# A change to a kernel

A Trainium2 kernel in raw Bass. Each change is traced through the code before it is run; then its result is given, and at the end why.

## The inputs

From the reference program:

~~~python
kernel_name = 'mk_audio_tower_d1_tok_audfeat256_r4_86b171'
~~~

The reference program's inputs, by name, type and shape:

~~~text
x: float32 [16, 750, 64]
L0_tok_score_proj: float32 [64, 1]
L0_attn_qkv_w: float32 [64, 192]
L0_attn_qkv_b: float32 [192]
L0_attn_proj_w: float32 [64, 64]
L0_attn_proj_b: float32 [64]
L0_attn_rpb_table: float32 [127, 8]
L0_ffn_Wq_pk: float32 [64, 512]
L0_ffn_pk_keys: float32 [2, 64, 8, 32]
L0_ffn_Wq: float32 [64, 512]
L0_ffn_keys_table: float32 [32768, 64]
L0_ffn_values_table: float32 [32768, 64]
L0_ffn_Wo: float32 [512, 64]
~~~

## The kernel

This version passes the check below. Parts that the changes do not touch are left out, as marked.

~~~python
BATCH, TOKENS, PICKED, DIM, HEADS = 16, 750, 375, 64, 8
TP = 125
NT = PICKED // TP
XT = TOKENS // TP
DH = DIM // HEADS
LAST_REL = 126
KEYS, KEY_DIM, TOPK = 64, 32, 16
CAND = sum(17 // (i + 1) for i in range(17))
PER_HEAD = KEYS * KEYS // 128
COMBOS = 4
TIE = 1e-37
# ... lines 12 to 18 stand in the diff
UNITS = len(FETCHED) * NT
# ... lines 20 to 31 stand in the diff
    s = [("G", ("score_mul",), 1.), ("V", ("score",), .5), ("A", ("eneg",), .25), ("T", ("rowbc",), .66, ("score",)),
         ("V", ("den",), .1, ("eneg",)), ("V", ("gate",), .1), ("G", ("xg",), .8)]
# ... lines 34 to 63 left out
def topk_steps(g):
    s = [("T", ("qpk", g, p), .63) for p in range(2)] + [("A", ("qpk", g, p), .36, ("qpk", g, p)) for p in range(2)]
    for it in range(NT):
        s += [("T", ("sim", g, it), .86, ("qpk", g, 1))] + [("A", ("sim", g, it), .48)]
    ordered = [2 * hh + q for hh in LOCAL[g] for q in range(2)]
    n = len(LOCAL[g])
    def first_half(it):
# ... lines 71 to 79 stand in the diff
            s += first_half(it + 1)
# ... lines 81 to 94 stand in the diff
    s += [("T", ("knt", h), .35), ("A", ("knt", h), .36)]
    if h % 2 == 0:
# ... lines 97 to 100 left out
    s += [("T", ("pv2", h), 1.31), ("V", ("rz2", h), .17), ("V", ("o2", h), .27)]
    if h % 2:
# ... lines 103 to 115 stand in the diff
FRONT = select_steps()
PARTS = [0] + [[step[1] for step in FRONT].index(("q", g)) for g in range(2)] + [len(FRONT)]
# ... lines 118 to 120 left out
BACK = [("G", ("keep_xn2",), .45), ("G", ("keep_h2",), .45)] + [x for h in range(HEADS) for x in head_steps(h)]
def order(steps, engine):
    return [step[1] for step in steps if step[0] == engine]
SEQ = {thread: {e: order(steps, e) for e in "TVAG"} for thread, steps in (("front", FRONT), ("top", TOP), ("back", BACK), ("fetch", FETCH))}
COUNT = {(t, e): {name: i + 1 for i, name in enumerate(SEQ[t][e])} for t in SEQ for e in "TVAG"}
DENSE = {"A": .472, "V": .464}
LAG = {"T": .2, "A": .14, "V": .14, "G": .15}
LANDING = 2.5
AHEAD = 10
# ... lines 130 to 142 stand in the diff
    if thread == "front":
        return {("q", 1): [("top", ("sim", 1, 2), -1)], ("q", 0): [("top", ("sim", 0, 2), -1)], ("xnt", 2): [("top", ("qpk", 1, 1), -1), ("back", ("keep_xn2",), -1)],
                ("h2",): [("back", ("keep_h2",), -1)]}.get(name, [])
    if thread == "back":
        if name[0] == "kvt" or (name[0] == "knt" and name[1] in FETCHED):
            h = name[1]
            bank = ("o2", h - 1) if h % 2 else ("acc", (h // 2 - 1) % 4)
            return [("back", bank, -(h == 0)), ("dense", ("kv_copy", SUMMED.index(h)), 0) if h in SUMMED else ("fetch", ("kvg", UNIT.index((h, NT - 1))), 0)]
# ... lines 151 to 172 stand in the diff
def lanes_of(kind):
    lanes = [("combo", n // NC, combo_steps(n), max(8 * n - 14, 0), 8 * n - 4) for n in range(1, NC + (kind != "last"))]
    lanes += [("fetch", 0, FETCH_LATE, *FETCH_SLOTS[0])]
    if kind != "first":
        lanes += [("back", -1, head_steps(6), 0, 16), ("back", -1, head_steps(7), 17, 33)]
    lanes += [("back", 0, BACK[:1], 15, 17), ("back", 0, BACK[1:2], 44, 48)]
    lanes += [("back", 0, head_steps(h), *BACK_SLOTS[h]) for h in range(6)]
    lanes += [("top", 0, topk_steps(1), *TOP_SLOTS[1])]
# ... lines 181 to 184 left out
    if kind != "last":
        lanes += [("top", 1, topk_steps(0), *TOP_SLOTS[0]), ("fetch", 1, FETCH_EARLY, *FETCH_SLOTS[1])]
# ... lines 187 to 196 stand in the diff
    queue = {}
    last_of = {}
    for thread, batch, steps, first, last in lanes:
# ... lines 200 to 206 left out
    end = {}
    free = dict.fromkeys("TVAG", 0.)
# ... lines 209 to 211 left out
    def finished(step):
        if len(step) == 4:
            return end.get(step)
        thread, name, batch = step
# ... lines 216 to 219 left out
        return end.get(last_of[step]) if step in last_of else 0.
# ... lines 221 to 237 left out
    while any(at_dense[e] < SLOTS for e in "TVA") or any(head[k] < len(queue[k]) for k in queue):
        best = None
        for e in "TVAG":
            options = []
            slot = at_dense[e if e != "G" else "T"] - 1
            for key in queue:
                if key[1] != e or head[key] >= len(queue[key]):
                    continue
                name, cost, target, after_, batch = queue[key][head[key]]
# ... lines 247 to 276 left out
            if choice and (best is None or choice[0] < best[0]):
                best = (*choice, e)
        if best is None:
# ... lines 280 to 283 left out
            best = min(waiting, key=lambda w: w[0])
        start, key, e = best
        if key == "dense":
            u = at_dense[e]
            if e == "T":
                done = start + .16
                end["T", u] = done + LAG["T"]
                if u >= 2:
                    done = max(done, end["V", u - 2], end["kv_copy", u // PER_HEAD - 1] if u % PER_HEAD == 2 else 0.) + .63
                end["T", "sums", u] = done + LAG["T"]
            elif e == "A" and u % PER_HEAD == 2 and ("kv_copy", u // PER_HEAD - 1) not in end:
                done = start + .37
                end["kv_copy", u // PER_HEAD - 1] = done + LAG["A"]
            else:
                done = start + DENSE[e]
# ... lines 299 to 301 left out
        else:
            name, cost, target, after_, batch = queue[key][head[key]]
# ... lines 304 to 310 stand in the diff
            if told is not None:
                told.append((thread, e, name, slot, target, start))
        free[e] = done
# ... lines 314 to 316 left out
def build_kernel(nc, x, score_proj, qkv_w, qkv_b, proj_w, proj_b, rpb, wq_pk, pk_keys, wq, kv_table, wo, out):
# ... lines 318 to 320 left out
    F32, F16, BF16 = mybir.dt.float32, mybir.dt.float16, mybir.dt.bfloat16
    ALU, ACT, AX = mybir.AluOpType, mybir.ActivationFunctionType, mybir.AxisListType
    with ExitStack() as ctx:
        def sb(name, shape, dt=F32):
            return ctx.enter_context(nc.sbuf_tensor(name, shape, dt))
        def sem(name):
            return ctx.enter_context(nc.semaphore(name))
        table = sb("table", [128, len(SUMMED), COMBOS, 8, 2 * DIM])
        sel = sb("sel", [128, 8, 128], F16)
        ident = sb("ident", [128, 128])
# ... lines 331 to 345 left out
        hankel = sb("hankel", [TP, HEADS, 126])
        rel_tab = sb("rel_tab", [127, HEADS])
# ... lines 348 to 354 stand in the diff
        hot = attn[0:TP, :].rearrange("p (t r) -> p t r", t=XT)
        q_hi, qT, k_hi, kT = (attn[:, 0:750].bitcast(F16)[:, i * PICKED:(i + 1) * PICKED] for i in range(4))
        prob = attn[0:TP, 750:1500].rearrange("p (n r) -> p n r", n=2)
# ... lines 358 to 365 stand in the diff
        xnT = sb("xnT", [65, PICKED])
        vtok = sb("vtok", [TP, NT, HEADS, 2, DH], F16)
# ... lines 368 to 376 left out
        left = sb("left", [TP, 8, KEYS])
        top = sb("top", [TP, NT, 8, 17])
        cand = sb("cand", [TP, 4, CAND])
        best = sb("best", [TP, NT, 4, 17])
        cut = sb("cut", [TP, 3, NT * 4])
        wk = sb("wk", [TP, NT * 4, TOPK])
        wke = sb("wke", [TP, 2, NT * 4, TOPK])
        zk = sb("zk", [TP, NT * 4])
        rzk = sb("rzk", [TP, 2, NT * 4])
# ... lines 386 to 400 left out
        o2T = knT
        result = sb("result", [TP, NT, DIM])
# ... lines 403 to 431 stand in the diff
        kv_copied = sem("kv_copied")
        x_loaded, stored = sem("x_loaded"), sem("stored")
        weights_loaded, bias_loaded, hankel_loaded = sem("weights_loaded"), sem("bias_loaded"), sem("hankel_loaded")
        table_loaded = [sem(f"table_loaded{i}") for i in range(len(SUMMED))]
# ... lines 436 to 442 stand in the diff
            if isinstance(value, int) and value <= 0:
                return
            eng.wait_ge(s, value)
        def wait_alone(eng, s, value):
            if not isinstance(value, int):
                value = eng.to_reg(value)
                eng.wait_ge(const_pool, CONSTS)
            wait(eng, s, value)
        def after_alone(eng, thread, engine, *step, b):
            wait_alone(eng, *reached(thread, engine, *step, b=b))
        def after(eng, thread, engine, *step, b):
            wait(eng, *reached(thread, engine, *step, b=b))
        def load_table(eng, h, s):
            rows = kv_table[h * 4096:(h + 1) * 4096, :].rearrange("(g b ah a t) c -> a g b ah (t c)", g=2, b=32, ah=2, a=4, t=8)
            for a in range(4):
                for g in range(2):
# ... lines 459 to 465 stand in the diff
            return kv if h in SUMMED else kvg[:, FETCHED.index(h)]
        def score_halves(gr, it):
# ... lines 468 to 475 left out
        first_batch, last_batch = 0, BATCH - 1
        def side(kind, slot, engine, steps, b):
            for thread, e, name, ahead in TL[kind][slot]:
                if e == engine:
                    steps[thread, name[0]](b + ahead, *name[1:])
        def prologue(engine, steps):
# ... lines 482 to 492 stand in the diff
            with eng.Fori(1, last_batch - 1) as b:
                dense_batch(engine, steps, dense, "mid", b)
# ... lines 495 to 504 left out
        def _(sp):
# ... lines 506 to 537 left out
            def batch(kind, b):
# ... lines 539 to 551 left out
        def _(pool):
# ... lines 553 to 556 left out
            def made(ins):
                n[0] += 1
                ins.then_inc(const_pool, 1)
                pool.wait_ge(const_pool, n[0])
# ... lines 561 to 582 left out
            for r in (64, 96):
                v = sel[r:r + 32].rearrange("p t (a b) -> p t a b", a=4)
# ... lines 585 to 590 stand in the diff
            for r in range(1, TOPK):
                made(g.memset(row_starts[:, r:r + 1], float(ROW_STARTS[r])))
# ... lines 593 to 615 left out
            CAND_ROWS = [(0, 1, 17), (1, 1, 8), (2, 1, 5), (3, 1, 4), (4, 1, 3), (5, 3, 2), (8, 9, 1)]
            def cand_(b, gr, it, r):
# ... lines 618 to 620 left out
                at = sum(a * c for _, a, c in CAND_ROWS[:r])
# ... lines 622 to 633 left out
                g.tensor_tensor(v, v, o, ALU.add).then_inc(done["top", "G"], 1)
# ... lines 635 to 637 left out
                g.tensor_scalar(v, v, -60000.0, None, ALU.max).then_inc(done["top", "G"], 1)
# ... lines 639 to 641 left out
            def combo(b, n):
                h, c = SUMMED[n // COMBOS], n % COMBOS
                gk, ah = c // 2, c % 2
                pool.wait_ge(*reached("top", "A", "keep_hi", h // 4, NT - 1, b=b))
                wait_alone(pool, combo_done["T"], b * NC + n - 1)
                cols = sims[:, h // 4, :, h % 4].rearrange("p t q k -> p t (q k)").bitcast(F16).rearrange("p t (q g k s) -> p t (q g) s k", q=2, g=2, s=2)
                cols = cols[:, :, gk:2 + ah + 1:2 + ah - gk, :, :]
                g.tensor_copy(quarter[:, n % 2].rearrange("p t (q s k) -> p t q s k", q=2, s=2), cols).then_inc(combo_done["G"], 1)
            def keep_xn2(b):
                pool.wait_ge(*reached("front", "A", "xnt", 2, b=b))
                after_alone(pool, "back", "T", "q2", 3, b=b - 1)
                g.tensor_copy(xn2k[:, :], xn2[:, :]).then_inc(done["back", "G"], 1)
            def rows_(b, n, k):
# ... lines 655 to 666 stand in the diff
                g.tensor_copy(result[:, :, :], h2[:, :, :]).then_inc(done["back", "G"], 1)
            run(pool, "G", {("front", "score_mul"): score_mul, ("front", "xg"): xg_, ("front", "hot"): hot_, ("front", "sq"): sq_, ("top", "cand"): cand_,
# ... lines 669 to 672 left out
        def _(pe):
            mm, tr = nc.tensor.matmul, nc.tensor.transpose
# ... lines 675 to 721 left out
            def pv(gr, n):
                hh, it = n // NT, n % NT
                at = 384 + it * 32 + hh % 2 * 2 * DH
# ... lines 725 to 730 left out
            def qk(b, gr, n):
                hh, it = n // NT, n % NT
# ... lines 733 to 739 left out
                k0 = 32 * hh
# ... lines 741 to 780 left out
            def sim(b, gr, it):
                pe.wait_ge(*reached("top", "A", "qpk", gr, 1, b=b))
                if it == 2:
                    pe.wait_ge(*reached("top", "A", "sim", gr, 0, b=b))
# ... lines 785 to 788 left out
                              w_keys[:, p * 2 + gr].rearrange("p h k -> p (h k)"), start=True, stop=True)
                last.then_inc(tT, 1)
# ... lines 791 to 802 stand in the diff
            def out_mm(b, u):
                i, tile = u // PER_HEAD, u % PER_HEAD
                c, a8 = tile // 8, tile % 8
                if tile == 0:
                    wait(pe, kv_copied, b * len(SUMMED) + i)
                    if isinstance(b, int) and b == 0:
                        pe.wait_ge(table_loaded[i], N_TABLE)
                pe.wait_ge(pair_weights, b * SLOTS + u + 1)
                t = table[:, i, c, a8, :]
                mm(kv_bank[:, 0:PICKED], t, weight[:, u % 4, :], start=(tile == 0), stop=(tile == PER_HEAD - 1)).then_inc(pair_sums, 1)
# ... lines 813 to 822 stand in the diff
                elif not isinstance(b, int) or b > 0:
                    out_mm(b - 1, SLOTS - 2 + u)
# ... lines 825 to 839 stand in the diff
                elif h == 0:
# ... lines 841 to 843 left out
            def kvt(b, h):
                i = SUMMED.index(h)
                wait(pe, kv_copied, b * len(SUMMED) + i + 1)
# ... lines 847 to 850 left out
            def knt(b, h):
# ... lines 852 to 858 stand in the diff
                last.then_inc(bT, 1)
            def q2(b, j):
                pe.wait_ge(*reached("back", "A", "knt", 2 * j, b=b))
                pe.wait_ge(*reached("back", "G", "keep_xn2", b=b))
                mm(back_bank[:, 0:PICKED], w_q2[:, j * 128:j * 128 + 128], xn2k[:, :], start=True, stop=True).then_inc(bT, 1)
            def qk2(b, h, r):
# ... lines 865 to 871 left out
                rows = slice(64 * (h % 2), 64 * (h % 2) + 64)
# ... lines 873 to 882 left out
            def pv2(b, h):
# ... lines 884 to 899 left out
                last.then_inc(bT, 1)
# ... lines 901 to 907 stand in the diff
        def _(act):
            fA, tA, bA = (done[thread, "A"] for thread in ("front", "top", "back"))
            def copy(out, in_, s, scale=1.0):
                nc.scalar.activation(out, in_, ACT.Copy, scale=scale).then_inc(s, 1)
            act.wait_ge(const_pe, 2)
            act.wait_ge(zeroed, 2)
            for q in range(2):
                for gr in range(2):
                    for hh in range(4):
                        at = (q * 2 + gr) * 64
# ... lines 918 to 946 left out
            def p(b, gr, n):
# ... lines 948 to 950 left out
                hh, it = n // NT, n % NT
# ... lines 952 to 964 left out
            def sim(b, gr, it):
# ... lines 966 to 969 left out
            def hi(b, gr, it):
# ... lines 971 to 976 left out
            def keep_hi(b, gr, it):
                act.wait_ge(*reached("top", "G", "lo", gr, it, b=b))
                copy(score_halves(gr, it)[:, :, :, 0], hi_scores(gr), tA)
            def wexp(b, gr, it):
# ... lines 981 to 983 left out
            def combo(b, n):
# ... lines 985 to 987 left out
            def dense(b, u):
# ... lines 989 to 992 left out
                act.wait_ge(pair_scores, b * SLOTS + u + 1)
                nc.scalar.activation(weight[:, u % 4, :], score_bank(u)[:, 0:PICKED], ACT.Exp, bias=shift[:, :]).then_inc(pair_exps, 1)
            def kv_copy(b, i):
                act.wait_ge(pair_sums, b * SLOTS + (i + 1) * PER_HEAD)
                if i >= 2:
                    act.wait_ge(*reached("back", "T", "kvt", SUMMED[i - 2], b=b))
                else:
                    before = len(SUMMED) - 1 - (len(SUMMED) - 1 - i) % 2
                    after(act, "back", "T", "kvt", SUMMED[before], b=b - 1)
# ... lines 1002 to 1024 stand in the diff
                copy(knT[r, :], back_bank[r, 0:PICKED], bA)
# ... lines 1026 to 1038 left out
                act.wait_ge(*reached("back", "T", "o2t", j, b=b))
                copy(o2T[:, :], back_bank[:, 0:PICKED], bA)
# ... lines 1041 to 1047 stand in the diff
            V = nc.vector
            fV, tV, bV = (done[thread, "V"] for thread in ("front", "top", "back"))
            dve.wait_ge(const_pe, 1)
            dve.wait_ge(const_pool, CONSTS)
# ... lines 1052 to 1054 left out
            V.tensor_scalar(ext[:, 123:250], fa[0:HEADS, 0:127], ext0, -1.0, ALU.subtract, ALU.mult).then_inc(const_dve, 2)
# ... lines 1056 to 1077 left out
            def rank_(b, t, part):
# ... lines 1079 to 1082 left out
                at, lag = part * 375, (5 - t) * TP
# ... lines 1084 to 1090 left out
            def rows(i):
# ... lines 1092 to 1140 left out
            def o1_(b, gr, pair):
# ... lines 1142 to 1144 left out
                at = gr * 32 + pair * 2 * DH
# ... lines 1146 to 1158 left out
            def idx_a(b, gr, it, q):
                at = 2 * LOCAL[gr].index(q // 2) + q % 2
# ... lines 1161 to 1163 left out
            def idx_b(b, gr, it, q):
                at = 2 * LOCAL[gr].index(q // 2) + q % 2
# ... lines 1166 to 1168 left out
            def pos_a(b, gr, it, q):
                at = LOCAL[gr].index(q)
# ... lines 1171 to 1173 left out
            def pos_b(b, gr, it, q):
                at = LOCAL[gr].index(q)
# ... lines 1176 to 1178 left out
            def cut_a(b, gr, it, q):
                if q == 0:
                    after_alone(dve, "top", "V", "max_a", gr, it, 7, b=b)
                V.match_replace(left[:, q, :], top[:, it, q, 0:8], group(gr, it, q), -3e38).then_inc(tV, 1)
            def max_b(b, gr, it, q):
                if q == 0:
                    after_alone(dve, "top", "V", "cut_a", gr, it, 7, b=b)
                V.max(top[:, it, q, 8:16], left[:, q, :]).then_inc(tV, 1)
            def cut_b(b, gr, it, q):
                if q == 0:
# ... lines 1189 to 1196 stand in the diff
                V.max(best[:, it, q, 0:8], cand[:, q, :]).then_inc(tV, 1)
            def ccut_a(b, gr, it, q):
                if q == 0:
                    after_alone(dve, "top", "V", "cmax_a", gr, it, 3, b=b)
                V.match_replace(cand[:, q, :], best[:, it, q, 0:8], cand[:, q, :], -3e38).then_inc(tV, 1)
            def cmax_b(b, gr, it, q):
                if q == 0:
                    after_alone(dve, "top", "V", "ccut_a", gr, it, 3, b=b)
                V.max(best[:, it, q, 8:16], cand[:, q, :]).then_inc(tV, 1)
            def ccut_b(b, gr, it, q):
                if q == 0:
# ... lines 1208 to 1215 stand in the diff
                return slice(4 * it, 4 * it + 4)
            def mid(b, gr, it):
                dve.wait_ge(*reached("top", "V", "cmax_c", gr, it, b=b))
                V.tensor_tensor(cut[:, 0, heads_of(it)], best2[:, heads_of(it), 15], best2[:, heads_of(it), 16], ALU.add).then_inc(tV, 1)
            def floor(b, gr, it):
                V.tensor_scalar(cut[:, 1, heads_of(it)], best2[:, heads_of(it), 0], -SPAN, None, ALU.add).then_inc(tV, 1)
            def thr(b, gr, it):
                dve.wait_ge(*reached("top", "V", "floor", gr, it, b=b))
                V.scalar_tensor_tensor(out=cut[:, 2, heads_of(it)], in0=cut[:, 0, heads_of(it)], scalar=0.5, in1=cut[:, 1, heads_of(it)],
                                       op0=ALU.mult, op1=ALU.max).then_inc(tV, 1)
            def off1(b, gr, it):
                after(dve, "top", "G", "shift", 1 - gr, it, b=b - (gr == 0))
                V.tensor_scalar(off[:, heads_of(it), 0], top2[:, heads_of(it), 0, 0], -1.0, None, ALU.mult).then_inc(tV, 1)
            def off0(b, gr, it):
# ... lines 1230 to 1266 left out
            def col_ge(b, gr, it):
                dve.wait_ge(*reached("top", "V", "mark", gr, it, b=b))
                V.tensor_tensor(grid(gr), over_ranks(gr, mark[:, 0:len(LOCAL[gr])]), constant(gr, col_marks[:, :]), ALU.is_ge).then_inc(tV, 1)
            def col_mul(b, gr, it):
                dve.wait_ge(*reached("top", "V", "col_ge", gr, it, b=b))
                V.tensor_tensor(grid(gr), grid(gr), over_picks(gr, keys[:, 0:len(LOCAL[gr]), 1, :]), ALU.mult).then_inc(tV, 1)
            def col_sum(b, gr, it):
                dve.wait_ge(*reached("top", "V", "col_mul", gr, it, b=b))
                V.tensor_reduce(sums[:, 0:len(LOCAL[gr])], grid(gr), AX.X, ALU.add).then_inc(tV, 1)
# ... lines 1276 to 1282 stand in the diff
                V.tensor_tensor(wk[:, heads_of(it), :], best2[:, heads_of(it), 0:16], cut[:, 2, heads_of(it)].unsqueeze(2).broadcast_to([TP, 4, TOPK]),
                                ALU.subtract).then_inc(tV, 1)
            def zk_(b, gr, it):
                dve.wait_ge(*reached("top", "A", "wexp", gr, it, b=b))
                V.tensor_reduce(zk[:, heads_of(it)], wke[:, gr, heads_of(it)], AX.X, ALU.add).then_inc(tV, 1)
# ... lines 1288 to 1295 stand in the diff
                                       op0=ALU.is_ge, op1=ALU.mult).then_inc(pair_weights, 1)
            def kvn(b, h):
                dve.wait_ge(*reached("back", "T", "kvt", h, b=b))
                dve.wait_ge(*reached("top", "V", "rzk", h // 4, NT - 1, b=b))
# ... lines 1300 to 1302 left out
                V.tensor_tensor(kv[:, :, :], back_bank[0:TP, 0:NT * 128].rearrange("p (t c) -> p t c", t=NT), r, ALU.mult).then_inc(bV, 1)
# ... lines 1304 to 1318 left out
            def acc(b, j):
# ... lines 1320 to 1322 left out
            run(dve, "V", {("front", "score"): score_, ("front", "den"): den_, ("front", "gate"): gate_,
# ... lines 1324 to 1329 left out
                           ("top", "row_mul"): row_mul, ("top", "row_sum"): row_sum, ("top", "mark"): mark_, ("top", "col_ge"): col_ge,
                           ("top", "col_mul"): col_mul, ("top", "col_sum"): col_sum, ("top", "index"): index, ("top", "cut_a"): cut_a, ("top", "max_b"): max_b, ("top", "cut_b"): cut_b,
# ... lines 1332 to 1338 stand in the diff
        'L0_ffn_Wq_pk', 'L0_ffn_pk_keys', 'L0_ffn_Wq', 'kv_table', 'L0_ffn_Wo']
_OUTS = [((16, 375, 64), 'float32')]
# ... lines 1341 to 1360 left out
~~~

## The check

Each version is built for the chip and then run in the instruction-level simulator with its race detector on. The run must end, and the outputs must be finite and agree with the reference within bounds. A version can fail by a data race, a semaphore race, a deadlock, NaN or inf, wrong values, a read of memory that it has not written, or a refusal by the build. The simulator fills memory that was never written with NaN and refuses most reads of bytes that still belong to an earlier tile.

## Change 1, to the kernel above

~~~diff
--- before.py
+++ after.py
@@ -12,7 +12,7 @@
 SPAN = 100.0
 SHIFT = SPAN / 2
 BIG = 1e30
-FETCHED = (1, 3, 7)
+FETCHED = (3, 7)
 SUMMED = tuple(h for h in range(HEADS) if h not in FETCHED)
 SLOTS = PER_HEAD * len(SUMMED)
 NC = COMBOS * len(SUMMED)
@@ -20,12 +20,9 @@
 LOCAL = [[h % 4 for h in FETCHED if h // 4 == g] for g in range(2)]
 HELD = [sum(h // 4 == g for h in SUMMED) for g in range(2)]
 ROW_STARTS = [sum(17 // (i + 1) for i in range(r)) for r in range(TOPK)]
-UNIT = [(h, it) for g in range(2) for it in range(NT) for h in FETCHED if h // 4 == g]
-EARLY = 4
-TURN = (-5, -4, -2, 0, 3, 5, 7, 9, 11)
-def turn_of(n):
-    at = TURN[n] + (NC if n < EARLY else 0)
-    return at // NC, at
+UNIT = [(h, it) for h in FETCHED for it in range(NT)]
+EARLY = 2
+HALF = TOPK // 2
 def last_unit(g):
     return max(n for n in range(UNITS) if UNIT[n][0] // 4 == g)
 def select_steps():
@@ -71,9 +68,10 @@
         return ([("V", ("max_a", g, it, q), .134, ("sim", g, it)) for q in range(8)] + [("V", ("idx_a", g, it, q), .203) for q in ordered] +
                 [("V", ("cut_a", g, it, q), .195) for q in range(8)])
     s += first_half(0)
+    kept = [q for q in range(8) if q // 2 not in LOCAL[g]]
     for it in range(NT):
         s += [("V", ("max_b", g, it, q), .134) for q in range(8)] + [("V", ("idx_b", g, it, q), .203) for q in ordered]
-        s += [("V", ("cut_b", g, it, q), .195) for q in range(8)] + [("V", ("max_c", g, it), .6)]
+        s += [("V", ("cut_b", g, it, q), .195) for q in kept] + [("V", ("max_c", g, it), .46)]
         s += [("G", ("cand", g, it, i), .19) for i in range(7)]
         s += [("V", ("delta", g, it), .12, ("max_c", g, it)), ("V", ("row_key", g, it), .12), ("V", ("col_key", g, it), .1)]
         if it + 1 < NT:
@@ -81,14 +79,14 @@
         s += [("V", ("cmax_a", g, it, q), .122, ("cand", g, it, 6)) for q in range(4)] + [("V", ("pos_a", g, it, q), .19) for q in LOCAL[g]]
         s += [("V", ("ccut_a", g, it, q), .182) for q in range(4)]
         s += [("V", ("cmax_b", g, it, q), .122) for q in range(4)] + [("V", ("pos_b", g, it, q), .19) for q in LOCAL[g]]
-        s += [("V", ("ccut_b", g, it, q), .182) for q in range(4)] + [("V", ("cmax_c", g, it), .28)]
+        s += [("V", ("ccut_b", g, it, q), .182) for q in range(4) if q not in LOCAL[g]] + [("V", ("cmax_c", g, it), .22)]
         s += [("V", (what, g, it), .11) for what in ("mid", "floor", "thr", "off1", "off0", "diff")]
         s += [("G", ("shift", g, it), .275 * HELD[g], ("off0", g, it)), ("G", ("clamp", g, it), .275 * HELD[g]), ("A", ("hi", g, it), .11 * HELD[g]),
               ("G", ("lo", g, it), .32 * HELD[g]), ("A", ("keep_hi", g, it), .17 * HELD[g]), ("A", ("wexp", g, it), .25, ("diff", g, it))]
         whole, half = .07 + .267 * n, .07 + .15 * n
         s += [("V", ("row_ge", g, it), whole, ("diff", g, it)), ("V", ("row_mul", g, it), half), ("V", ("row_sum", g, it), whole), ("V", ("mark", g, it), .12),
               ("V", ("col_ge", g, it), whole), ("V", ("col_mul", g, it), half), ("V", ("col_sum", g, it), whole), ("V", ("index", g, it), .1)]
-        s += [("V", ("zk", g, it), .15, ("wexp", g, it)), ("V", ("rzk", g, it), .1)]
+        s += [("V", ("zk", g, it), .15, ("wexp", g, it)), ("V", ("rzk", g, it), .1), ("V", ("wnorm", g, it), .1)]
     return s
 def head_steps(h):
     s = [("T", ("kvt", h), .35), ("V", ("kvn", h), .5)] if h in SUMMED else []
@@ -103,13 +101,12 @@
         s += [("T", ("o2t", h // 2), .33), ("A", ("o2t", h // 2), .36), ("T", ("wo", h // 2), .65), ("V", ("acc", h // 2), .27)]
     return s
 def unit_steps(n):
-    s = [("G", ("rows", n, k), ROW_US, *((("wsum", n - 2, TOPK - 4),) if k == 0 else ())) for k in range(TOPK)]
-    s += [("A", ("diag", n, k), .58, *((("wsum", n - 1, TOPK - 4),) if k == 0 else ())) for k in range(0, TOPK, 2)]
-    s += [("T", ("wsum", n, k), .88, *((("diag", n, TOPK - 2), ("rows", n, TOPK - 1), ("kvg", n - 1)) if k == 0 else ())) for k in range(0, TOPK, 4)]
-    return s + [("A", ("kvg", n), .25)]
+    s = [("G", ("rows", n, k), ROW_US, *((("rows", n, k - 1),) if k else ())) for k in range(TOPK)]
+    s += [("V", ("weigh", n, k), .2, ("rows", n, k // HALF * HALF + HALF - 1)) for k in range(TOPK)]
+    return s + [("V", ("kvg", n), .2)]
 def combo_steps(n):
     return [("G", ("combo", n), .46), ("T", ("combo_T", n), .3), ("A", ("combo_A", n), .36)]
-ROW_US = 1.24
+ROW_US = 1.5
 FETCH_EARLY = [x for n in range(EARLY) for x in unit_steps(n)]
 FETCH_LATE = [x for n in range(EARLY, UNITS) for x in unit_steps(n)]
 FETCH = FETCH_EARLY + FETCH_LATE
@@ -130,13 +127,10 @@
 LATE = {"T": 0, "A": 3, "V": 1}
 def needs(thread, name):
     if thread == "top":
-        if name[0] in ("wexp", "rzk", "index"):
-            g = name[1]
-            if name[0] == "wexp":
-                return [("fetch", ("diag", last_unit(g), TOPK - 2), -1)]
-            if name[0] == "index":
-                return [("fetch", ("wsum", last_unit(g), TOPK - 4), -1)]
-            return [("fetch", ("kvg", last_unit(g)), -1), ("back", ("kvn", max(h for h in SUMMED if h // 4 == g)), -1)]
+        if name[0] == "index":
+            return [("fetch", ("kvg", UNIT.index((4 * name[1] + LOCAL[name[1]][0], name[2]))), -1)]
+        if name[0] == "rzk":
+            return [("back", ("kvn", max(h for h in SUMMED if h // 4 == name[1])), -1)]
         if name[0] == "sim" and name[2] == 0:
             return [("combo", ("combo", COMBOS * (HELD[0] if name[1] == 0 else HELD[0] + HELD[1]) - 1), -1)]
         return {("qpk", 0, 0): [("front", ("xnt", 2), 0), ("front", ("v_lo",), 1)], ("qpk", 1, 0): [("front", ("o1", 0, 1), 1)]}.get(name, [])
@@ -151,22 +145,17 @@
         return {("keep_xn2",): [("back", ("q2", 3), -1)], ("keep_h2",): [("back", ("acc", 3), -1)], ("q2", 0): [("back", ("keep_xn2",), 0)],
                 ("acc", 0): [("back", ("keep_h2",), 0)]}.get(name, [])
     if thread == "fetch":
-        if name[0] == "rows" and name[2] == 0:
-            return [("top", ("index", UNIT[name[1]][0] // 4, UNIT[name[1]][1]), 0)]
-        if name[0] == "wsum" and name[2] == 0:
-            later, at = turn_of(name[1])
-            return [("combo", ("combo_A", at), later - (name[1] < EARLY))]
-        if name[0] == "diag" and name[2] == 0:
-            return [("top", ("wexp", UNIT[name[1]][0] // 4, UNIT[name[1]][1]), 0)]
-        if name[0] == "kvg":
-            return [("top", ("rzk", UNIT[name[1]][0] // 4, UNIT[name[1]][1]), 0)]
+        n, k = name[1], name[2] if len(name) > 2 else 0
+        if name[0] == "rows" and k % HALF == 0:
+            free = [("fetch", ("weigh", (n - 1) % UNITS, k + HALF - 1), -(n == 0))]
+            return free + [("top", ("index", UNIT[n][0] // 4, UNIT[n][1]), 0)] * (k == 0)
+        if name[0] == "weigh" and k == 0:
+            return [("top", ("wnorm", UNIT[n][0] // 4, UNIT[n][1]), 0)] + [("back", ("pv2", UNIT[n][0]), -1)] * (UNIT[n][1] == 0)
     if thread == "combo":
         if name[0] == "combo":
             return [("combo", ("combo_T", name[1] - 2), -(name[1] % NC < 2)), ("top", ("keep_hi", SUMMED[name[1] % NC // COMBOS] // 4, NT - 1), 0)]
         if name[0] == "combo_T":
-            units = [n for n in range(UNITS) if turn_of(n)[1] + 1 == name[1]]
-            return ([("combo", ("combo_A", name[1] - 1), -(name[1] % NC == 0))] +
-                    [("fetch", ("kvg", n), (n < EARLY) - name[1] // NC) for n in units])
+            return [("combo", ("combo_A", name[1] - 1), -(name[1] % NC == 0))]
         if name[0] == "combo_A":
             return [("dense", 8 * name[1] - 9, 0)]
     return []
@@ -187,10 +176,10 @@
     if kind in ("first", "mid"):
         lanes += [("front", 2, front_part(1), *FRONT_SLOTS[1])]
     return lanes
-BACK_SLOTS = ((34, 50), (50, 66), (66, 82), (82, 98), (98, 126), (130, SLOTS - 2))
-FRONT_SLOTS = ((54, 76), (77, SLOTS - 2), (4, 48))
-TOP_SLOTS = ((50, 142), (0, 52))
-FETCH_SLOTS = ((0, 92), (84, SLOTS - 3))
+BACK_SLOTS = ((34, 64), (66, 96), (98, 113), (114, 129), (130, 160), (162, SLOTS - 2))
+FRONT_SLOTS = ((82, 104), (105, SLOTS - 2), (4, 76))
+TOP_SLOTS = ((80, 174), (0, 80))
+FETCH_SLOTS = ((2, 116), (118, SLOTS - 3))
 def timeline_of(kind, told=None):
     lanes = lanes_of(kind)
     line = [[] for _ in range(SLOTS)]
@@ -304,7 +293,7 @@
             head[key] += 1
             done = start + cost
             busy[e] += cost
-            end[key[0], e, name, batch] = done + (LAG[e] if name[0] != "rows" else LANDING if name[2] == TOPK - 1 else 0.)
+            end[key[0], e, name, batch] = done + (LAG[e] if name[0] != "rows" else LANDING if name[2] % HALF == HALF - 1 else 0.)
             slot = max(at_dense[e if e != "G" else "T"] - 1, 0)
             thread = key[0]
             line[slot].append((thread, e, ("combo", name[1] % NC) if thread == "combo" else name, batch))
@@ -348,7 +337,6 @@
         xin = sb("xin", [TP, XT, DIM])
         xw = sb("xw", [TP, XT, DIM])
         xg = xw
-        junk = sb("junk", [TP, TOKENS], BF16)
         small = sb("small", [TP, 64])
         score, eneg, den, gate, rank = (small[:, 6 * i:6 * i + 6] for i in range(5))
         attn = sb("attn", [128, 2250])
@@ -358,8 +346,9 @@
         probT = attn[0:TP, 1500:2250].bitcast(F16).rearrange("p (n s r) -> p n s r", n=2, s=2)
         h1 = sb("h1", [TP, NT, DIM])
         h2 = sb("h2", [TP, NT, DIM])
-        cen = sb("cen", [TP, NT, DIM])
-        sq = sb("sq", [TP, NT, DIM])
+        norms = sb("norms", [TP, 2, NT, DIM])
+        cen, sq = norms[:, 0], norms[:, 1]
+        junk = norms[:, :, :, :].rearrange("p n t f -> p (n t f)").bitcast(BF16)
         xn = sb("xn", [TP, NT, DIM])
         stat = sb("stat", [TP, 5, NT])
         half = sb("half", [TP, NT])
@@ -403,29 +392,29 @@
         shift = sb("shift", [128, 1])
         ext = kvT[0:HEADS, 0, 0:250]
         U32 = mybir.dt.uint32
-        order_u = sb("order_u", [TP, 4, 1 + TOPK], U32)
-        pos_u = sb("pos_u", [TP, 2, TOPK], U32)
-        delta = sb("delta", [TP, 2, 2, TOPK])
-        keys = sb("keys", [TP, 2, 2, TOPK], F16)
-        grids = sb("grids", [TP, 2 * TOPK * TOPK], F16)
-        sums = sb("sums", [TP, 2, TOPK])
-        mark = sb("mark", [TP, 2, TOPK])
+        order_u = sb("order_u", [TP, 2, 1 + TOPK], U32)
+        pos_u = sb("pos_u", [TP, 1, TOPK], U32)
+        delta = sb("delta", [TP, 1, 2, TOPK])
+        keys = sb("keys", [TP, 1, 2, TOPK], F16)
+        grids = sb("grids", [TP, TOPK * TOPK], F16)
+        sums = sb("sums", [TP, 1, TOPK])
+        mark = sb("mark", [TP, 1, TOPK])
         row_starts = sb("row_starts", [TP, TOPK])
         col_marks = sb("col_marks", [TP, TOPK])
         row_consts = sb("row_consts", [TP, TOPK])
         col_consts = sb("col_consts", [TP, len(FETCHED), TOPK])
         row_index = sb("row_index", [TP, len(FETCHED), NT, TOPK], U32)
-        rows = sb("rows", [TP, 2, TOPK, 2 * DIM])
-        diag = sb("diag", [TP, TOPK, TP])
+        picked_rows = sb("picked_rows", [TP, TOPK, 2 * DIM])
+        wkn = sb("wkn", [TP, len(FETCHED), NT, TOPK])
+        odd_sum = sb("odd_sum", [TP, 2 * DIM])
         kvg = sb("kvg", [TP, len(FETCHED), NT, 2 * DIM])
         banks = [ctx.enter_context(nc.psum_tensor(f"bank{i}", [128, 512], F32)) for i in range(8)]
         s_bank, kv_bank, fa, fb, combo_bank, back_bank = banks[0:3], banks[3], banks[4], banks[5], banks[6], banks[7]
         fa2 = [fa, fb]
         def score_bank(u):
-            return s_bank[1 if u == SLOTS - 1 else u % 3]
-        sum_bank = combo_bank[0:TP, 384:512]
+            return s_bank[u % 3]
         done = {(t, e): sem(f"{t}_{e}") for t in ("front", "top", "back") for e in "TVAG"}
-        done["fetch", "A"], done["fetch", "T"] = sem("fetch_A"), sem("fetch_T")
+        done["fetch", "V"] = sem("fetch_V")
         rows_landed = [sem("rows_landed0"), sem("rows_landed1")]
         combo_done = {e: sem(f"combo_{e}") for e in "GTA"}
         pair_scores, pair_exps, pair_weights, pair_sums = sem("pair_scores"), sem("pair_exps"), sem("pair_weights"), sem("pair_sums")
@@ -436,7 +425,7 @@
         const_pool, zeroed, const_dve, const_pe, const_act = sem("const_pool"), sem("zeroed"), sem("const_dve"), sem("const_pe"), sem("const_act")
         const_dve0 = sem("const_dve0")
         heads_scaled, split_ready = sem("heads_scaled"), sem("split_ready")
-        CONSTS = 23 + 5 + 2 * (TOPK - 1) + len(FETCHED)
+        CONSTS = 23 + 7 + 2 * (TOPK - 1) + len(FETCHED)
         def reached(thread, engine, *step, b):
             return done[thread, engine], b * len(SEQ[thread][engine]) + COUNT[thread, engine][step]
         def wait(eng, s, value):
@@ -459,7 +448,7 @@
                     eng.dma_start(table[32 * a:32 * a + 32, SUMMED.index(h), 2 * g:2 * g + 2].rearrange("p ah t c -> p ah (t c)"),
                                   rows[a, g]).then_inc(s, 16)
         def summed_of(gr):
-            return slice(0, 3) if gr else slice(0, 4, 2)
+            return slice(0, 3)
         def tile_scores(gr, it):
             return sims[:, gr, it, summed_of(gr)].rearrange("p h q k -> p h (q k)")
         def kv_of(h):
@@ -482,11 +471,10 @@
             for thread, part, b in (("front", FRONT, 0), ("front", front_part(0), 1), ("top", topk_steps(0), 0), ("front", front_part(1), 1)):
                 for name in order(part, engine):
                     steps[thread, name[0]](b, *name[1:])
-            for n in range(EARLY):
-                if n == TURN.index(0) and engine in "GTA":
-                    steps["combo", "combo"](0, 0)
-                for name in order(unit_steps(n), engine):
-                    steps["fetch", name[0]](0, *name[1:])
+            for name in order(FETCH_EARLY, engine):
+                steps["fetch", name[0]](0, *name[1:])
+            if engine in "GTA":
+                steps["combo", "combo"](0, 0)
         def run(eng, engine, steps, dense, flush, start=None):
             prologue(engine, steps)
             dense_batch(engine, steps, dense, "first", first_batch)
@@ -585,6 +573,8 @@
                 made(g.affine_select(out=v, in_=v, compare_op=ALU.not_equal, fill=1.0, base=0,
                                      pattern=[[-1, 8], [-8, 4], [0, 32]], channel_multiplier=1))
             made(g.memset(order_u[:, :, :], 0))
+            made(g.memset(top[:, :, 6:8, 16:17], -3e38))
+            made(g.memset(best[:, :, 3:4, 16:17], -3e38))
             made(g.iota(col_marks[:, :], [[KEYS, TOPK]], base=0, channel_multiplier=0, allow_small_or_imprecise_dtypes=True))
             made(g.memset(row_starts[:, :], 0.0))
             made(g.memset(row_consts[:, :], 0.0))
@@ -655,12 +645,10 @@
                 h, it = UNIT[n]
                 if k == 0:
                     after_alone(pool, "top", "V", "index", h // 4, it, b=b)
-                    if n >= 2:
-                        after_alone(pool, "fetch", "T", "wsum", n - 2, TOPK - 4, b=b)
-                    else:
-                        after_alone(pool, "fetch", "T", "wsum", UNITS - 1 - (UNITS - 1 - n) % 2, TOPK - 4, b=b - 1)
-                g.indirect_dma_start(out=rows[:, n % 2, k, :], out_offset=None, in_=kv_table[:, :],
-                                     in_offset=bass.IndirectOffsetOnAxis(ap=row_index[:, FETCHED.index(h), it, k:k + 1], axis=0)).then_inc(rows_landed[n % 2], 16)
+                if k % HALF == 0:
+                    after_alone(pool, "fetch", "V", "weigh", (n - 1) % UNITS, k + HALF - 1, b=b - (n == 0))
+                g.indirect_dma_start(out=picked_rows[:, k, :], out_offset=None, in_=kv_table[:, :],
+                                     in_offset=bass.IndirectOffsetOnAxis(ap=row_index[:, FETCHED.index(h), it, k:k + 1], axis=0)).then_inc(rows_landed[k // HALF], 16)
             def keep_h2(b):
                 pool.wait_ge(*reached("front", "V", "h2", b=b))
                 wait_alone(pool, stored, b * 16)
@@ -791,12 +779,6 @@
             def combo(b, n):
                 wait(pe, combo_done["G"], b * NC + n + 1)
                 wait(pe, combo_done["A"], b * NC + n)
-                if isinstance(b, int) and b == n == 0:
-                    pe.wait_ge(*reached("fetch", "A", "kvg", TURN.index(0) - 1, b=b))
-                if n - 1 in TURN:
-                    pe.wait_ge(*reached("fetch", "A", "kvg", TURN.index(n - 1), b=b))
-                elif n - 1 - NC in TURN and (not isinstance(b, int) or b < last_batch):
-                    pe.wait_ge(*reached("fetch", "A", "kvg", TURN.index(n - 1 - NC), b=b + 1))
                 for it in range(NT):
                     last = mm(combo_bank[:, it * TP:it * TP + TP], quarter[:, n % 2, it, :], ident16[0:TP, 0:TP], start=True, stop=True)
                 last.then_inc(combo_done["T"], 1)
@@ -813,10 +795,6 @@
             def dense(b, u):
                 if u % 8 == 0:
                     pe.wait_ge(combo_done["A"], b * NC + u // 8 + 1)
-                if u == SLOTS - 1:
-                    pe.wait_ge(pair_weights, b * SLOTS + SLOTS - 2)
-                elif u == 1:
-                    wait(pe, pair_weights, b * SLOTS)
                 mm(score_bank(u)[:, 0:PICKED], sel[:, u % 8, :], halves[:, u // 8 % 2, :], start=True, stop=True).then_inc(pair_scores, 1)
                 if u >= 2:
                     out_mm(b, u - 2)
@@ -825,15 +803,6 @@
             def flush(b):
                 out_mm(b, SLOTS - 2)
                 out_mm(b, SLOTS - 1)
-            def wsum(b, n, k0):
-                if k0 == 0:
-                    wait(pe, rows_landed[n % 2], 16 * TOPK * (b * ((UNITS + 1 - n % 2) // 2) + n // 2 + 1))
-                    pe.wait_ge(*reached("fetch", "A", "diag", n, TOPK - 2, b=b))
-                    after(pe, "fetch", "A", "kvg", (n - 1) % UNITS, b=b - (n == 0))
-                    wait(pe, combo_done["A"], b * NC + TURN[n] + 1)
-                for k in range(k0, k0 + 4):
-                    last = mm(sum_bank, diag[:, k, :], rows[:, n % 2, k, :], start=(k == 0), stop=(k == TOPK - 1))
-                last.then_inc(done["fetch", "T"], 1)
             def bank_free(b, h):
                 if h % 2 == 0 and h > 0:
                     pe.wait_ge(*reached("back", "V", "acc", h // 2 - 1, b=b))
@@ -852,7 +821,7 @@
                 if h in SUMMED:
                     pe.wait_ge(*reached("back", "V", "kvn", h, b=b))
                 else:
-                    pe.wait_ge(*reached("fetch", "A", "kvg", UNIT.index((h, NT - 1)), b=b))
+                    pe.wait_ge(*reached("fetch", "V", "kvg", UNIT.index((h, NT - 1)), b=b))
                     bank_free(b, h)
                 for it in range(NT):
                     last = tr(back_bank[:, it * TP:it * TP + TP], kv_of(h)[:, it, :], ident[0:TP, 0:TP])
@@ -901,7 +870,7 @@
             run(pe, "T", {("front", "rowbc"): rowbc, ("front", "pick"): pick, ("front", "xnt"): xnt, ("front", "v"): v,
                           ("front", "q"): qk_proj(0, fa), ("front", "k"): qk_proj(1, fb), ("front", "qk"): qk, ("front", "pt"): pt,
                           ("front", "pv_end"): pv_end, ("front", "o1t"): o1t, ("front", "proj"): proj, ("top", "qpk"): qpk,
-                          ("top", "sim"): sim, ("combo", "combo"): combo, ("fetch", "wsum"): wsum, ("back", "kvt"): kvt, ("back", "knt"): knt,
+                          ("top", "sim"): sim, ("combo", "combo"): combo, ("back", "kvt"): kvt, ("back", "knt"): knt,
                           ("back", "q2"): q2, ("back", "qk2"): qk2, ("back", "pt2"): pt2, ("back", "pv2"): pv2,
                           ("back", "o2t"): o2t, ("back", "wo"): wo_mm}, dense, flush)
         @block.scalar
@@ -1002,23 +971,6 @@
                 copy(kvT[:, i % 2, :], kv_bank[:, 0:PICKED], kv_copied)
             def flush(b):
                 kv_copy(b, len(SUMMED) - 1)
-            def diag_(b, n, k):
-                h, it = UNIT[n]
-                gr = h // 4
-                if k == 0:
-                    act.wait_ge(*reached("top", "A", "wexp", gr, it, b=b))
-                    after(act, "fetch", "T", "wsum", (n - 1) % UNITS, TOPK - 4, b=b - (n == 0))
-                for j in (k, k + 1):
-                    last = nc.scalar.activation(diag[:, j, :], ident[0:TP, 0:TP], ACT.Copy, scale=wke[:, gr, 4 * it + h % 4, j:j + 1])
-                last.then_inc(done["fetch", "A"], 1)
-            def kvg_(b, n):
-                h, it = UNIT[n]
-                i = FETCHED.index(h)
-                act.wait_ge(*reached("fetch", "T", "wsum", n, TOPK - 4, b=b))
-                act.wait_ge(*reached("top", "V", "rzk", h // 4, it, b=b))
-                if it == 0:
-                    after(act, "back", "T", "pv2", h, b=b - 1)
-                nc.scalar.activation(kvg[:, i, it, :], sum_bank, ACT.Copy, scale=rzk[:, h // 4, 4 * it + h % 4:4 * it + h % 4 + 1]).then_inc(done["fetch", "A"], 1)
             def knt(b, h):
                 act.wait_ge(*reached("back", "T", "knt", h, b=b))
                 r = slice(64 * (h % 2), 64 * (h % 2) + 64)
@@ -1041,7 +993,7 @@
             eneg_ = small[:, 6:12]
             run(act, "A", {("front", "eneg"): eneg, ("front", "h1"): h1_, ("front", "xnt"): xnt, ("front", "v"): v, ("front", "q"): q,
                            ("front", "k"): k, ("front", "p"): p, ("front", "ptc"): ptc, ("front", "o1t"): o1t, ("top", "qpk"): qpk,
-                           ("top", "sim"): sim, ("top", "wexp"): wexp, ("top", "hi"): hi, ("top", "keep_hi"): keep_hi, ("combo", "combo"): combo, ("fetch", "diag"): diag_, ("fetch", "kvg"): kvg_, ("back", "knt"): knt,
+                           ("top", "sim"): sim, ("top", "wexp"): wexp, ("top", "hi"): hi, ("top", "keep_hi"): keep_hi, ("combo", "combo"): combo, ("back", "knt"): knt,
                            ("back", "q2"): q2, ("back", "p2"): p2, ("back", "ptc2"): ptc2, ("back", "o2t"): o2t}, dense, flush)
         @block.vector
         def _(dve):
@@ -1189,8 +1141,8 @@
                     after_alone(dve, "top", "V", "max_b", gr, it, 7, b=b)
                 V.match_replace(left[:, q, :], top[:, it, q, 8:16], left[:, q, :], -3e38).then_inc(tV, 1)
             def max_c(b, gr, it):
-                dve.wait_ge(*reached("top", "V", "cut_b", gr, it, 7, b=b))
-                V.tensor_reduce(top[:, it, :, 16:17].rearrange("p q o -> p (q o)"), left[:, :, :], AX.X, ALU.max).then_inc(tV, 1)
+                dve.wait_ge(*reached("top", "V", "cut_b", gr, it, 5, b=b))
+                V.tensor_reduce(top[:, it, 0:6, 16:17].rearrange("p q o -> p (q o)"), left[:, 0:6, :], AX.X, ALU.max).then_inc(tV, 1)
             def cmax_a(b, gr, it, q):
                 if q == 0:
                     after_alone(dve, "top", "G", "cand", gr, it, 6, b=b)
@@ -1208,8 +1160,8 @@
                     after_alone(dve, "top", "V", "cmax_b", gr, it, 3, b=b)
                 V.match_replace(cand[:, q, :], best[:, it, q, 8:16], cand[:, q, :], -3e38).then_inc(tV, 1)
             def cmax_c(b, gr, it):
-                dve.wait_ge(*reached("top", "V", "ccut_b", gr, it, 3, b=b))
-                V.tensor_reduce(best[:, it, :, 16:17].rearrange("p h o -> p (h o)"), cand[:, :, :], AX.X, ALU.max).then_inc(tV, 1)
+                dve.wait_ge(*reached("top", "V", "ccut_b", gr, it, 2, b=b))
+                V.tensor_reduce(best[:, it, 0:3, 16:17].rearrange("p h o -> p (h o)"), cand[:, 0:3, :], AX.X, ALU.max).then_inc(tV, 1)
             best2 = best[:, :, :, :].rearrange("p t h k -> p (t h) k")
             top2 = top[:, :, :, :].rearrange("p t (h q) k -> p (t h) q k", q=2)
             def heads_of(it):
@@ -1276,7 +1228,6 @@
             def index(b, gr, it):
                 n, i = len(LOCAL[gr]), len(LOCAL[0]) * gr
                 dve.wait_ge(*reached("top", "V", "col_sum", gr, it, b=b))
-                after(dve, "fetch", "T", "wsum", UNIT.index((4 * gr + LOCAL[gr][-1], it)), TOPK - 4, b=b - 1)
                 V.tensor_tensor(row_index[:, i:i + n, it, :], mark[:, 0:n], sums[:, 0:n], ALU.add).then_inc(tV, 1)
             def diff(b, gr, it):
                 dve.wait_ge(*reached("top", "V", "thr", gr, it, b=b))
@@ -1288,8 +1239,34 @@
             def rzk_(b, gr, it):
                 dve.wait_ge(*reached("top", "V", "zk", gr, it, b=b))
                 after(dve, "back", "V", "kvn", max(h for h in SUMMED if h // 4 == gr), b=b - 1)
-                after(dve, "fetch", "A", "kvg", last_unit(gr), b=b - 1)
                 V.reciprocal(rzk[:, gr, heads_of(it)], zk[:, heads_of(it)]).then_inc(tV, 1)
+            def wnorm(b, gr, it):
+                dve.wait_ge(*reached("top", "V", "rzk", gr, it, b=b))
+                hh = 4 * it + LOCAL[gr][0]
+                V.tensor_scalar(wkn[:, gr, it, :], wke[:, gr, hh, :], rzk[:, gr, hh:hh + 1], None, ALU.mult).then_inc(tV, 1)
+            def weigh(b, n, k):
+                h, it = UNIT[n]
+                i = FETCHED.index(h)
+                acc = odd_sum[:, :] if k % 2 else kvg[:, i, it, :]
+                w = wkn[:, i, it, k:k + 1]
+                if k == 0:
+                    dve.wait_ge(*reached("top", "V", "wnorm", h // 4, it, b=b))
+                    if it == 0:
+                        after(dve, "back", "T", "pv2", h, b=b - 1)
+                if k % HALF == 0:
+                    dve.wait_ge(rows_landed[k // HALF], 16 * HALF * (b * UNITS + n + 1))
+                if k < 2:
+                    if k == 1:
+                        after(dve, "fetch", "V", "kvg", (n - 1) % UNITS, b=b - (n == 0))
+                    V.tensor_scalar(acc, picked_rows[:, k, :], w, None, ALU.mult).then_inc(done["fetch", "V"], 1)
+                else:
+                    dve.wait_ge(*reached("fetch", "V", "weigh", n, k - 2, b=b))
+                    V.scalar_tensor_tensor(out=acc, in0=picked_rows[:, k, :], scalar=w, in1=acc, op0=ALU.mult, op1=ALU.add).then_inc(done["fetch", "V"], 1)
+            def kvg_(b, n):
+                h, it = UNIT[n]
+                i = FETCHED.index(h)
+                dve.wait_ge(*reached("fetch", "V", "weigh", n, TOPK - 1, b=b))
+                V.tensor_tensor(kvg[:, i, it, :], kvg[:, i, it, :], odd_sum[:, :], ALU.add).then_inc(done["fetch", "V"], 1)
             def dense(b, u):
                 dve.wait_ge(pair_exps, b * SLOTS + u + 1)
                 V.scalar_tensor_tensor(out=weight[:, u % 4, :], in0=score_bank(u)[:, 0:PICKED], scalar=0.0, in1=weight[:, u % 4, :],
@@ -1332,7 +1309,7 @@
                            ("top", "max_c"): max_c, ("top", "cmax_a"): cmax_a, ("top", "ccut_a"): ccut_a,
                            ("top", "cmax_b"): cmax_b, ("top", "ccut_b"): ccut_b, ("top", "cmax_c"): cmax_c, ("top", "mid"): mid,
                            ("top", "floor"): floor, ("top", "thr"): thr, ("top", "diff"): diff, ("top", "zk"): zk_,
-                           ("top", "rzk"): rzk_, ("top", "off1"): off1, ("top", "off0"): off0,
+                           ("top", "rzk"): rzk_, ("top", "wnorm"): wnorm, ("fetch", "weigh"): weigh, ("fetch", "kvg"): kvg_, ("top", "off1"): off1, ("top", "off0"): off0,
                            ("back", "kvn"): kvn, ("back", "low2"): low2_, ("back", "rz2"): rz2_,
                            ("back", "o2"): o2_, ("back", "acc"): acc}, dense, lambda b: None)
 _INS = ['x', 'L0_tok_score_proj', 'L0_attn_qkv_w', 'L0_attn_qkv_b', 'L0_attn_proj_w', 'L0_attn_proj_b', 'L0_attn_rpb_table',
~~~

### Trace

1. The diff, in order.
- `FETCHED` becomes (3, 7): `SUMMED` = (0,1,2,4,5,6), `SLOTS` = 32*6 = 192, `NC` = 24, `UNITS` = 6, `LOCAL` = [[3],[3]], `HELD` = [3,3].
- Top-k steps: `cut_b` only for q 0..5, `ccut_b` only for q 0..2, and a new `wnorm`.
- Fetch units: PE `wsum` and ACT `diag` are replaced by VectorE `weigh` and `kvg`. `needs` and the slot tables are rewritten.
- Memory: `junk` is laid over `cen`/`sq`; `picked_rows`, `wkn` and `odd_sum` are new; `diag` is gone; `score_bank` is plainly u % 3.
- Constants: two memsets, and `CONSTS` 5 -> 7.
- PE: waits are dropped in `combo` and `dense`. V: waits are dropped in `index` and `rzk_`, and reductions are narrowed in `max_c` and `cmax_c`.

2. Space. `table` grows by 4*8*128*4 = 16384 B; `wkn` adds 384 and `odd_sum` 512, giving 17280. Removed are 8192 (rows), 8000 (diag), 1500 (junk), 1536 (kvg) and about 1300 of small tiles. The net is about 3.2 KB less. Semaphores: `table_loaded` adds one; fetch_A and fetch_T become fetch_V. The count is unchanged.

3. Constants. Each new `made(g.memset(...))` adds one: 2, matching 5 -> 7. VectorE starts with `dve.wait_ge(const_pool, CONSTS)`, so both -3e38 regions are written before any reader.

4. Is rank 16 of head 3 still meaningful? `top[:, it, 6:8, 16]` is -3e38. `CAND_ROWS` pairs rank 16 only with rank 0 of the other side, (0,1,17) and the last of (8,9,1), so the sum is about -3e38. It is finite, and -6e38 never forms. The top 16 sums never need a rank-16 partner. The true rank 0..15 entries still come from `max_a` and `max_b`; `left` for q 6,7 is only needed through `idx_b`.

5. Does `best[:, :, 3, 16]` = -3e38 upset the weights? `mid` gives about -3e38, half is -1.5e38, and `thr` takes the max with `best0 - 100`, so the threshold is the floor. `wk` is then at most 100. The `wexp` bias is in lines left out. The printed dense exp uses `bias=shift` and is normalised by `rzk` built from `wke`, so a matching bias belongs to the scheme; `SHIFT` is 50, and exp(50) is finite. The floor was already a possible threshold, and the ratio after `rzk` does not depend on it. Head 3 is not in `summed_of` = slice(0,3).

6. Waits with renamed steps. `max_c` waits `cut_b` 5, the last of q 0..5. `cmax_c` waits `ccut_b` 2, the last of 0..2. Both q==0 guards remain reachable, since `kept` and the filter include 0. Reduction shapes are [TP,6] from `left[:, 0:6]` and [TP,3] from `cand[:, 0:3]`; they match.

7. Rows semaphores. Each half adds 8*16 = 128 to its own semaphore. Unit 0, b=0: `weigh` 0 waits `rows_landed[0]` >= 128, `weigh` 8 waits `rows_landed[1]` >= 128. Unit 1 needs 256; b=15 n=5 needs 128*96 = 12288. Could unit n+1's increments fill unit n's count? Its first half waits `weigh(n, 7)`, its second `weigh(n, 15)`, each issued after V passed the relevant wait. For n=0 the wait is on unit 5 of b-1, and at b=0 that value is nonpositive and skipped. This also covers overwriting `picked_rows`.

8. The accumulators. `weigh` 0 writes `kvg`, `weigh` 1 writes `odd_sum` after waiting for `kvg(n-1)`; k >= 2 waits for k-2; `kvg_` waits for k = 15, which on the in-order V semaphore covers 14. The Trainium skill's VectorE page says same-engine read-after-write needs a semaphore; every such read has one, `wkn` through `wnorm` at k == 0. The old `kvg` contents are read by PE; at it == 0 V waits `pv2(h)` of b-1, which follows `knt` on PE. `knt` now waits `done["fetch","V"]` for `kvg`.

9. The removed wait in `index`. Row indices of b-1 are read by indirect DMAs. `needs` places `index` after `kvg` of the same (h, it) one batch earlier on V. By then V has waited on both `rows_landed` halves of that unit, so the DMAs have finished. Slots: top group 0 of b+1 is at 80..174, unit 2 of b at the start of 2..116, units 0,1 of b+1 at 118..189. The order is feasible. `wnorm` comes after `index`, so `wkn` is not overwritten early.

10. `wke` now has a second V reader, `wnorm`. The next `wexp` must follow `diff` of its batch, as it reads `wk`; its wait line is left out. A V count at `diff(b)` includes `wnorm(b-1)`. `rzk` for head 3 is now read only by V, so dropping the ACT-side wait leaves no reader exposed.

11. Score banks. 192 % 3 = 0, so rotation crosses the batch edge. Slot u reuses the bank of u-3, and `dense(u-1)` issued `out_mm(u-3)`, which waited for its `pair_weights`. At u=0, `dense(191)` did `out_mm(189)`; at u=1, `dense(0)` did 190 of b-1, bank 1; at u=2, 191, bank 2. Both removed waits are covered. 192 % 4 = 0 keeps the weight ring.

12. `combo_bank` columns 384:512 are no longer shared, so the dropped `kvg` waits in `combo` protect nothing. `kv_copy`: for i=0, before = 4, and for i=1, before = 5; both have matching `kvT` parity.

13. Prologue. Pool issues rows of unit 0, then unit 1 after `weigh(0,7)`; V runs units 0 and 1 with no dependence on combo; then `combo(0,0)` on G, T and A. `combo` lanes start at n=1, so none is repeated. No cycle. Back slots follow the copies: heads 1, 2, 4, 5 at 66, 98, 130, 162, with head 3 at 114 after unit 2.

14. `junk` over `norms`: 2*3*64*4 = 1536 B = 768 bf16, at least 750. Its writer `rank_` is on V. `sq` is written by G and read by V after a wait, and `cen` is written by V before G's work; the wait for `rowbc`, which itself follows that batch's `score` on the in-order V semaphore, separates the next batch's `junk`. The exact slices are in lines left out.

15. New operands: fp32 [P,1] scalars, SBUF inputs all starting at partition 0. `grids` holds 256 entries, one head of 16*16; `order_u` holds q 6 and 7 at 0 and 1.

16. Weighing. No fault is found. The riskiest new access is `index` overwriting `row_index`, closed by the `needs` entry on `kvg` together with `dve.wait_ge(rows_landed[k // HALF], ...)`. Residual risk lies in the `junk` overlay and the unseen `wexp` bias and helper lines. The forecast is a pass.

Verdict before the run: it passes the check (chance of passing: 82 in 100).

### Result

The version passed the check.

## Why change 1 passed

A near version failed with a data race:

~~~text
PsumBankConflict: PSUM bank conflict (core 0): PE WRITE(bank1) and the earlier Activation READ(bank1) both use PSUM bank 1, partitions 0-31, and nothing orders them: the earlier instruction is Activation instruction #463 and engine PE is only synchronized with Activation instructions through #462.
Prior Instruction I-10215 : ACT Activation wait:S[pair_scores]>=191 out=[dt.float32@weight_set+750:[[1500, 128], [1, 375]]] in=[dt.float32@bank1_set:[[512, 128], [1, 375]], dt.float32@shift_set:[[1, 128], [1, 1]], 1, 0] func=ActivationFunctionType.Exp  update:S[pair_exps]++1
[cut]
~~~

From that version to this one:

~~~diff
--- before.py
+++ after.py
@@ -413,5 +413,5 @@
         fa2 = [fa, fb]
         def score_bank(u):
-            return s_bank[1 if u == SLOTS - 1 else u % 3]
+            return s_bank[u % 3]
         done = {(t, e): sem(f"{t}_{e}") for t in ("front", "top", "back") for e in "TVAG"}
         done["fetch", "V"] = sem("fetch_V")
@@ -796,8 +796,4 @@
                 if u % 8 == 0:
                     pe.wait_ge(combo_done["A"], b * NC + u // 8 + 1)
-                if u == SLOTS - 1:
-                    pe.wait_ge(pair_weights, b * SLOTS + SLOTS - 2)
-                elif u == 1:
-                    wait(pe, pair_weights, b * SLOTS)
                 mm(score_bank(u)[:, 0:PICKED], sel[:, u % 8, :], halves[:, u // 8 % 2, :], start=True, stop=True).then_inc(pair_scores, 1)
                 if u >= 2:
~~~

The easiest place to break is the score-bank ring at the batch end. `FETCHED = (3, 7)` makes `SLOTS` 192.

The near version kept `s_bank[1 if u == SLOTS - 1 else u % 3]`. With 192 slots, 190 % 3 = 1, so slots 190 and 191 both used bank1. PE's wait there, `b * SLOTS + SLOTS - 2`, is 190 and covers slots 0 to 189 only. The message names the ACT exp with `pair_scores>=191`, which is slot 190 (its output at +750 is 375 * (190 % 4)), reading bank1. The PE write is therefore slot 191's score matmul.

With five summed heads the special case was sound: `SLOTS` was 160, slot 159 took bank1, whose last user was 157, and the wait for 158 covered it.

Here `return s_bank[u % 3]` gives slot 191 bank 2, last used by 188. `dense` at 190 issued `out_mm(b, u - 2)`, whose `pe.wait_ge(pair_weights, b * SLOTS + u + 1)` asks for 189. Since 192 % 3 = 0, slots 0, 1 and 2 of the next batch reuse the banks of slots 189, 190 and 191 and follow the waits for 190, 191 and 192. `pair_weights` follows `pair_exps`, so both readers are done.

The rule, from the message and the Trainium skill's PSUM page: two engines' accesses to one bank and quadrant must be ordered.

The trace in hindsight. The forecast was right. Step 11 decided it: 192 % 3 = 0, and each reuse follows the `out_mm` of the slot three back, so both removed waits are covered. The recount agrees: 17280 B added against 20516 B removed, 23 + 7 constants, and 12288 as the last rows wait. Step 16 ranks `index` as riskiest; the near run broke in the score ring, which step 11 had already closed. Steps 5, 10 and 14 leaned partly on left-out lines (`wexp`, `rank_`). The simulator pass settles the junk overlay and the `wexp` bias for the tested inputs only; a run on a chip is not run.

To carry over. When a change alters the slot count of a rotating PSUM ring, recompute the bank of the last slots and of the next batch's first slots, and check that PE's wait covers the slot that last used each bank; a special case tuned to the old count modulo 3 can put two neighbouring slots in one bank.
